# A change to a kernel

A Trainium2 kernel in raw Bass for eight cores. Each change is traced through the code before it is run; then its result is given, and at the end why.

## The inputs

The reference program's inputs, by name, type and shape, before any split over the cores:

~~~text
x: float32 [32, 64, 256]
ctx_512: float32 [32, 64, 64]
L0_attn_q_w: float32 [256, 256]
L0_attn_q_b: float32 [256]
L0_attn_k_w: float32 [256, 256]
L0_attn_k_b: float32 [256]
L0_attn_v_w: float32 [256, 256]
L0_attn_v_b: float32 [256]
L0_attn_o_w: float32 [256, 256]
L0_attn_o_b: float32 [256]
L0_xattn_q_norm_w: float32 [256]
L0_xattn_k_norm_w: float32 [64]
L0_xattn_w_out: float32 [256, 256]
L0_ffn_Wq: float32 [256, 256]
L0_ffn_Wk: float32 [256, 256]
L0_ffn_Wv: float32 [256, 256]
L0_ffn_Wo: float32 [256, 256]
L0_ffn_w_ln1: float32 [256]
L0_ffn_w_ln2: float32 [256]
L0_ffn_Wr: float32 [8, 256]
L0_ffn_Wg: float32 [8, 512, 256]
L0_ffn_Wu: float32 [8, 512, 256]
L0_ffn_Wd: float32 [8, 256, 512]
L1_attn_w_qkv: float32 [384, 256]
L1_attn_b_qkv: float32 [384]
L1_attn_w_out: float32 [256, 256]
L1_attn_b_out: float32 [256]
L1_xattn_Wq: float32 [2048, 256]
L1_xattn_w_kc_q: float32 [16, 128, 192]
L1_xattn_w_kc_kv: float32 [16, 128, 64]
L1_xattn_W_qr: float32 [16, 192, 64]
L1_xattn_W_kr: float32 [16, 64, 64]
L1_xattn_Wo: float32 [256, 2048]
L1_ffn_weight_up: float32 [1024, 256]
L1_ffn_weight_down: float32 [256, 1024]
L1_ffn_norm_weight: float32 [256]
L1_ffn_gamma: float32 [256]
~~~

## The kernel

This version passes the check below. Parts that the changes do not touch are left out, as marked.

~~~python
from collections import namedtuple
from contextlib import ExitStack
import math
import numpy as np
import concourse.bass as bass
from concourse import mybir
ALU = mybir.AluOpType
ACT = mybir.ActivationFunctionType
AX = mybir.AxisListType
F32 = mybir.dt.float32
BF16 = mybir.dt.bfloat16
F32R = mybir.dt.float32r
U32 = mybir.dt.uint32
CORES = 8
B, S, D = 32 // CORES, 64, 256
# ... lines 16 to 20 left out
E, I = 8, 512
# ... lines 22 to 54 left out
def shape_tables():
# ... lines 56 to 72 left out
    fold = [(0, 0), (1, 0), (1, 1), (2, 1)]
    out["mask_fold"] = np.stack([(t * P + r) // QH == 2 * p + h for t, p in fold for h in range(2)], 1)
# ... lines 75 to 82 left out
    def __init__(self, sem, base=0):
        self.sem, self.base = sem, base
# ... lines 85 to 90 left out
def wait_done(eng, sem, unit, times=1):
    eng.wait_ge(sem.sem, sem.base + (unit + 1) * times)
def wait_freed(eng, sem, unit, back, times=1):
# ... lines 94 to 98 left out
def decoder(nc, dram, out):
    with ExitStack() as ctx:
        def sbuf(name, shape, dt=F32):
            return ctx.enter_context(nc.sbuf_tensor(name, shape, dt))
        def signals_of(prefix, names):
            return {n: Signal(ctx.enter_context(nc.semaphore(f"{prefix}_{n}"))) for n in names.split()}
# ... lines 105 to 129 left out
        ps = ctx.enter_context(nc.psum_tensor("ps", [P, 8, 512], F32))
# ... lines 131 to 236 left out
        def dve_low_x(L, unit, slot):
            wait_done(nc.vector, L.s.xe, unit)
            own = slice(unit * P, (unit + 1) * P)
            nc.vector.tensor_tensor(XT_r[:, :, own], ps[:, unit, 0:KC * P].rearrange("p (k t) -> p k t", k=KC),
                                    x_high[:, :, own].bitcast(F32), ALU.subtract).then_inc(fold.x_low.sem, 1)
# ... lines 242 to 565 left out
        def latent_keys_pool():
            nc.gpsimd.wait_ge(fold.kv.sem, 4)
# ... lines 568 to 578 left out
        def latent_values_act():
            act, s = nc.scalar, latent.s
            act.wait_ge(s.zero.sem, s.zero.base + 1)
            act.wait_ge(fold.kv.sem, 4)
# ... lines 583 to 593 left out
        def keep_warm(bank, n):
            for _ in range(n):
                nc.tensor.matmul(ps[:, bank, :], ident_bf[:, :], causal[:, :], start=True, stop=True)
        def soft_pe(L):
            s, pe = L.s, nc.tensor
            def project(i, k):
# ... lines 600 to 602 left out
                if L.kind == "cross":
                    keep_warm(5, 2 if p else 18)
# ... lines 605 to 610 left out
                if L.kind == "self0":
                    if p == PAIRS - 1:
                        keep_warm(2, 2)
# ... lines 614 to 667 left out
                                           start=True, stop=True)
                        else:
                            for a in range(2):
                                n = b if L.kind == "cross" else 2 * a + b
                                mm = pe.matmul(score_banks(L, u)[rb, c, a * 256:(a + 1) * 256], qT[rc, slot, a, rb],
                                               kbd[rc, slot, n * 256:(n + 1) * 256], start=False, stop=True,
                                               skip_group_check=True)
                mm.then_inc(s.scored.sem, 1)
            def turn(i, k):
                u, us, p, slot, a = at(L, i, k)
                if L.kind == "latent":
                    wait_freed(pe, s.ptc0, u, 1)
                    keep_warm(2, (8, 0)[u])
                elif L.kind != "self1":
                    if u:
                        wait_done(pe, s.subbed, 0, 2)
                    keep_warm(turn_bank(L, u, 0), 2 - 2 * u)
                else:
                    wait_freed(pe, s.avT, u, 2)
                    if u == 0:
                        pe.wait_ge(fold.dve.sem, FOLD_WIDE)
                if L.kind == "self1":
                    wait_done(pe, s.exped, u)
                for half, copied, full in ((0, s.ptc0, s.pt0), (1, s.ptc1, s.pt1)):
                    if L.kind == "latent":
                        pe.wait_ge(s.normed.sem, s.normed.base + 2 * u + half + 1)
                    elif L.kind != "self1":
                        pe.wait_ge(s.exped.sem, s.exped.base + 2 * u + half + 1)
                    if L.kind in ("self1", "latent"):
                        wait_freed(pe, copied, u, 1)
                    for n in range(4):
                        mm = pe.transpose(ps[:, turn_bank(L, u, half), n * P:(n + 1) * P], sd[:, us, (4 * half + n) * P:(4 * half + n + 1) * P],
                                          T.ident)
                    mm.then_inc(full.sem, 1)
            def latent_values(i, k):
                u, us, p, slot, a_unit = at(L, i, k)
                wait_done(pe, s.ptc0, u)
                wait_done(pe, s.vbd, p)
                for c in range(2):
                    if c == 1:
                        wait_done(pe, s.ptc1, u)
                    wide = ps[:, VALUE_BANKS[u][c], :].rearrange("p (n b t) -> p n b t", n=4, b=2)
                    for b in range(2):
                        mm = pe.matmul(wide[:, :, b, :], vbd[:, slot, b * P:(b + 1) * P], pT[:, 4 * c:4 * c + 4, 64 * b:64 * b + 64],
                                       start=True, stop=True)
                    mm.then_inc(s.av.sem, 1)
            def values(i, k):
                u, us, p, slot, a_unit = at(L, i, k)
                if L.kind == "self1":
                    wait_freed(pe, s.normed, u, 1)
                wait_done(pe, s.vbd, p)
                wait_done(pe, s.ptc0, u)
                heads, (out_heads, width), turned_p = head_values(L, slot), head_sums(L, u), turned_exp(L, u)
                for n in range(8):
                    if n == 4:
                        wait_done(pe, s.ptc1, u)
                    c, a, g = n // 4, n // 2 % 2, n % 2
                    m = n if L.kind == "self1" else 4 * a + 2 * c + g
                    for b in range(2):
                        rb = slice(64 * b, 64 * b + 64)
                        mm = pe.matmul(out_heads[rb, m, :], turned_p[:, n, rb], heads[:, b, {"cross": g, "self0": n, "self1": n % 4}[L.kind], :],
                                       start=True, stop=True)
                mm.then_inc(s.av.sem, 1)
            def turn_heads(i, k):
                u, us, p, slot, a_unit = at(L, i, k)
                if L.kind != "self1":
                    wait_done(pe, s.subbed, PAIRS - 1, 2)
                elif u + 1 < 2 * PAIRS:
                    wait_done(pe, s.ptc0, u + 1)
                wait_freed(pe, s.avT, u, 1)
                wait_done(pe, s.normed, u)
                bank, wide = TURNED[L.kind]
                for at0 in range(0, wide, P):
                    mm = pe.transpose(ps[:, bank, at0:at0 + P], head_out[:, us, at0:at0 + P], T.ident)
                mm.then_inc(s.avt.sem, 1)
            def project_out(i, k):
                u, us, p, slot, a_unit = at(L, i, k)
                if a_unit != L.upp - 1:
                    return
                if L.kind == "latent":
# ... lines 748 to 754 stand in the diff
                if L.kind != "self1":
                    wait_done(pe, s.subbed, PAIRS - 1, 2)
                pairs = {"cross": [(avT[:, us, a], early.x_o, a) for a in range(2)],
                         "self0": [(avT[:, us, a], early.f_o, a) for a in range(2)],
                         "self1": [(avT[:, a, 0], l1a_w.a_o, a) for a in range(2)],
                         "latent": [(c_parts[p][:, a, n], None, (b, n)) for n in range(8) for a, b in PRODUCTS]}[L.kind]
                for n, (lhs, w, at0) in enumerate(pairs):
                    rhs = o_parts[:, at0[0], at0[1]] if w is None else w[:, at0 * D:(at0 + 1) * D]
                    mm = pe.matmul(ps[:, out_bank(L, p), 0:D], lhs, rhs, start=n == 0, stop=n == len(pairs) - 1)
                mm.then_inc(s.o.sem, 1)
            def turn_x(i, k):
                u, us, p, slot, a = at(L, i, k)
                if L.kind == "cross":
                    if p == PAIRS - 1:
                        return
                    keep_warm(3, 3)
# ... lines 771 to 777 stand in the diff
            if L.kind == "latent":
                run(pe, L, [(scores, g.scores), (turn, g.turn), (latent_values, g.turn), (project_out, g.out + 1)])
                return
            stages = [(scores, g.scores)] + ([(project, g.project)] if L.kind == "self1" else []) + ([(project_values, g.values_in)] if L.kind != "cross" else [])
            stages += [(turn, g.turn)] + (fold_stage(fold_pe, 0, FOLD_EARLY) if L.kind == "self1" else []) + [(turn_heads, g.out)]
            stages += [(values, g.turn), (project_out, g.out)]
            stages += [(turn_x, g.turn_x)] + (fold_stage(fold_pe, 1, FOLD_EARLY) if L.kind == "self1" else [(project, g.project)])
            run(pe, L, stages)
        def soft_act(L):
            s, act = L.s, nc.scalar
            def copy_xt(i, k):
                u, us, p, slot, a = at(L, i, k)
                if L.kind == "cross" and p == PAIRS - 1:
                    return
                if a == L.upp - 1:
                    act_copy_xt(L, p, slot)
            def split_ahead(i, k):
                if k == 0:
                    split_high_act(0, 2)
                    split_high_act(1, 0)
                else:
                    act.wait_ge(fold.kv.sem, 4)
                    split_high_act(1, 1)
                    split_high_act(1, 2)
            def copy_last_xt(i, k):
                if k == 0:
                    act_copy_xt(cross, PAIRS - 1, PAIRS - 1)
            def copy_qkv(i, k):
                u, us, p, slot, a = at(L, i, k)
                if a:
                    return
                wait_done(act, s.qk_t if L.kind == "cross" else s.qk_psum, p)
                wait_freed(act, s.scored, p, 2, L.upp)
                if L.kind in ("cross", "self0"):
                    act.activation(qT[:, slot], ps[:, q_bank(L, p), 0:256].rearrange("p (a t) -> p a t", a=2),
                                   ACT.Copy).then_inc(s.q.sem, 1)
                else:
                    for m in range(2):
                        ins = act.activation(qT[:, slot, m], ps[:, 6, m * P:(m + 1) * P], ACT.Identity, bias=SM.l1_qb[:, m:m + 1])
                    ins.then_inc(s.q.sem, 1)
                    wait_freed(act, s.kbd, p, 2)
                    act.activation(kT[:, slot, 0], ps[:, 6, 256:384], ACT.Identity, bias=SM.l1_kb).then_inc(s.k.sem, 1)
            def spread_v(i, k):
                u, us, p, slot, a = at(L, i, k)
                if L.kind == "self1":
                    return
                wait_freed(act, s.av, p, 2, 2 if L.kind == "latent" else 1)
                if L.kind == "self0":
                    wait_done(act, s.v_psum, p)
                wait_done(act, s.zero, 1)
                for b in range(2):
                    rb = slice(64 * b, 64 * b + 64)
                    for x in range(2):
                        rx = slice(64 * x, 64 * x + 64)
                        dst = head_values(L, slot)[rx, b, :, 16 * x:16 * x + 16].rearrange("p (c a g) d -> p c a g d", c=2, a=2)
                        src = ps[rb, 5, 256:512].rearrange("p (a c g x d) -> p a c g x d", a=2, c=2, g=2, x=2)
                        for c in range(2):
                            ins = act.activation(dst[:, c], src[:, :, c, :, x, :], ACT.Copy)
                ins.then_inc(s.vbd.sem, 1)
            def exponent(i, k):
                u, us, p, slot, a = at(L, i, k)
                if L.kind == "self1":
                    wait_done(act, s.subbed, u)
                    act.activation(sd[:, us], sd[:, us], ACT.Exp, scale=L.scale).then_inc(s.exped.sem, 1)
                    return
                for c in range(2):
                    act.wait_ge(s.subbed.sem, s.subbed.base + 2 * u + c + 1)
                    own = sd[:, us, c * 512:(c + 1) * 512]
                    act.activation(own, own, ACT.Exp, scale=L.scale).then_inc(s.exped.sem, 1)
            def square(i, k):
                u, us, p, slot, a = at(L, i, k)
                act_square(L, p, slot)
            def copy_pt(i, k):
                u, us, p, slot, a = at(L, i, k)
                wait_done(act, s.pt0, u)
                if L.kind == "self1":
                    wait_freed(act, s.av, u, 1)
                to = turned_exp(L, u)
                act.activation(to[:, 0:4], ps[:, turn_bank(L, u, 0), :].rearrange("p (n t) -> p n t", n=4), ACT.Copy).then_inc(s.ptc0.sem, 1)
                wait_done(act, s.pt1, u)
# ... lines 858 to 1079 left out
        def soft_pool(L):
# ... lines 1081 to 1083 left out
            if L.kind == "self0":
                pool.wait_ge(fold.kv.sem, 4)
# ... lines 1086 to 1335 left out
        PIECES = 3
        piece_of = lambda view, n: view[..., n * WE // PIECES:(n + 1) * WE // PIECES]
        def split_high_act(e, n):
            nc.scalar.wait_ge((ld.expert0, ld.expert1)[e % 2].sem, 16 * (e // 2) + 16)
            nc.scalar.activation(piece_of(w_parts[e % 2][:, 0], n), piece_of(raw[e % 2], n), ACT.Copy).then_inc(moe.w_high.sem, 1)
        def split_low(eng, done, e, n):
            eng.wait_ge(moe.w_high.sem, PIECES * e + n + 1)
            low, full, high = piece_of(w_parts[e % 2][:, 1], n), piece_of(raw[e % 2], n), piece_of(w_parts[e % 2][:, 0], n).bitcast(F32)
            shares = 2 if done is moe.w_low_pool else 1
            for m in range(shares):
                own = slice(m * WE // PIECES // shares, (m + 1) * WE // PIECES // shares)
                ins = eng.tensor_tensor(low[:, own], full[:, own], high[:, own], ALU.subtract)
            ins.then_inc(done.sem, 1)
        def moe_pool():
            pool = nc.gpsimd
            pool.wait_ge(moe.gap.sem, 1)
            pool.tensor_tensor(share[:, 0], tst[:, 9:10].broadcast_to([P, PAIRS]), share[:, 0], ALU.pow).then_inc(moe.ex.sem, 1)
            pool.wait_ge(moe.cw.sem, 1)
            for e in range(E):
                if e >= 2:
                    pool.wait_ge(moe.acc.sem, PAIRS * (e - 1))
                pool.tensor_copy(cwe[:, e % 2], cw[:, e]).then_inc(moe.cwe.sem, 1)
                if e >= 2:
                    pool.wait_ge(moe.down.sem, PAIRS * (e - 1))
                    split_low(pool, moe.w_low_pool, e, 2)
                if 1 <= e < E - 1:
                    split_low(pool, moe.w_low_pool, e + 1, 0)
                if e < 2:
                    ternary_scale_pool(e)
        norm = named(stats=Signal(moe.top.sem, PAIRS), aggr=Signal(moe.idx.sem, PAIRS), eps=Signal(moe.gap.sem, 1),
                     rstd=Signal(moe.ex.sem, 1), x=Signal(lin.s.an.sem, PAIRS), xtr=Signal(lin.s.atr.sem, PAIRS), **signals_of("norm", "table"),
                     xe=Signal(lin.s.anT.sem, PAIRS))
        norm_stats = stat[:, 0:PAIRS * 6].rearrange("p (t n) -> p t n", t=PAIRS)
        norm_moments = stat[:, 96:96 + 2 * PAIRS].rearrange("p (t n) -> p t n", t=PAIRS)
        norm_rstd = stat[:, 128:128 + PAIRS]
        def norm_dve():
            dve = nc.vector
            for p in range(PAIRS):
                dve.bn_stats(norm_stats[:, p], X[:, p, :]).then_inc(norm.stats.sem, 1)
            for p in range(PAIRS):
                dve.wait_ge(norm.stats.sem, norm.stats.base + p + 1)
                dve.bn_aggr(norm_moments[:, p], norm_stats[:, p]).then_inc(norm.aggr.sem, 1)
            dve.wait_ge(norm.aggr.sem, norm.aggr.base + PAIRS)
            dve.tensor_scalar(norm_rstd, norm_moments[:, :, 1], LN_EPS, None, ALU.add).then_inc(norm.eps.sem, 1)
            dve.wait_ge(norm.rstd.sem, norm.rstd.base + 1)
            for p in range(PAIRS):
                dve.tensor_scalar(X[:, p, :], X[:, p, :], norm_moments[:, p, 0:1], norm_rstd[:, p:p + 1], ALU.subtract,
                                  ALU.mult).then_inc(norm.x.sem, 1)
        def norm_pool():
            nc.gpsimd.wait_ge(norm.eps.sem, norm.eps.base + 1)
            nc.gpsimd.tensor_tensor(norm_rstd, norm_rstd, T.negsq.broadcast_to([P, PAIRS]), ALU.pow).then_inc(norm.rstd.sem, 1)
        def norm_pe():
            for n in range(FOLD_EARLY):
                fold_pe(n)
            keep_warm(1, 2)
            for n in range(PAIRS // 2):
                for q in range(2):
                    nc.tensor.wait_ge(norm.x.sem, norm.x.base + 2 * n + q + 1)
                    for kc in range(KC):
                        at0 = kc * 2 * P + q * P
                        mm = nc.tensor.transpose(ps[:, n, at0:at0 + P], X[:, 2 * n + q, kc * P:(kc + 1) * P], T.ident)
                mm.then_inc(norm.xtr.sem, 1)
        def norm_act():
            for n in range(FOLD_EARLY):
                fold_act(n)
            nc.scalar.activation(tst[:, 8:9], tst[:, 7:8], ACT.Exp).then_inc(norm.table.sem, 1)
            for n in range(PAIRS // 2):
                nc.scalar.wait_ge(norm.xtr.sem, norm.xtr.base + n + 1)
                nc.scalar.activation(XT[:, :, 2 * n * P:2 * (n + 1) * P], ps[:, n, :].rearrange("p (k t) -> p k t", k=KC),
                                     ACT.Copy).then_inc(norm.xe.sem, 1)
        fold = named(**signals_of("fold", "psum act dve kv"), low=Signal(lin.s.low.sem, 2 * PAIRS),
                     x_low=Signal(lin.s.vb.sem, PAIRS))
        lw = part(big, LATENT)
        fold_q = mid_r[:, :].rearrange("p (a k n) -> p a k n", a=2, k=KC)
        fold_s = [v.rearrange("p (g x n c) -> p g x n c", g=4, x=2, n=4)
                  for v in (big_r[:, 8192:12288], big_r[:, 4096:8192])]
        fold_s_full = big[:, 4096:8192].rearrange("p (g x n c) -> p g x n c", g=4, x=2, n=4)
        TILE_PAIRS = [(0, 0), (1, 0), (1, 1), (2, 1)]
        steps = [("q", h) for h in range(H1)] + [("o", n) for n in range(8)] + [("s", n) for n in range(8)]
        FOLD_BANKS = (4, 5, 2, 3)
# ... lines 1416 to 1422 stand in the diff
                first += [first[-1] + turn[0], first[-1] + sum(turn)]
            stages = []
            for lag in range(0, len(FOLD_TURNS), 2 * PAIRS):
                def stage(i, k, lag=lag):
                    turn = lag + 2 * PAIRS * i + k
                    if turn < len(FOLD_TURNS):
                        for n in range(max(done, first[2 * turn + place]), first[2 * turn + place + 1]):
                            do(n)
                stages.append((stage, lag))
            return stages
        def fold_pe(n):
            pe = nc.tensor
            kind, at0 = steps[n]
            bank = fold_bank(n)
            if at0 == 0:
                for load in {"q": (ld.latent_q, ld.latent_kq), "o": (ld.latent_o,), "s": (ld.latent_s,)}[kind]:
                    pe.wait_ge(load.sem, 16)
            if n >= 4:
                pe.wait_ge(fold.dve.sem, n - 3 if n < FOLD_WIDE + 2 else n - 1)
            if kind == "q":
                for kc in range(KC):
                    mm = pe.matmul(bank[:, kc * QC:(kc + 1) * QC], lw.wq[:, at0 * D + kc * P:at0 * D + (kc + 1) * P],
                                   lw.wkcq[:, at0 * QC:(at0 + 1) * QC], start=True, stop=True)
            elif kind == "s":
                g, x = at0 // 2, at0 % 2
                for m, (t, pair) in enumerate(TILE_PAIRS):
                    row = x * H1 * QH + (3 * g + t) * P
                    mm = pe.matmul(bank[:, m * P:(m + 1) * P], lw.wqr[0:KV, row:row + P],
                                   lw.wkr[0:KV, (4 * g + 2 * pair) * KV:(4 * g + 2 * pair + 2) * KV], start=True, stop=True)
            else:
                c, hp = at0 // 4, at0 % 4
                for x in range(2):
                    h = 2 * (2 * hp + x) + c
                    mm = pe.matmul(bank[64 * x:64 * x + 64, 0:D], lw.wkckv[:, h * KV:(h + 1) * KV], lw.wo[:, h * D:(h + 1) * D],
                                   start=True, stop=True)
            mm.then_inc(fold.psum.sem, 1)
        def fold_places(n):
            kind, at0 = steps[n]
            bank = fold_bank(n)
            if kind == "q":
                parts = [mid_r[:, a * 6144:(a + 1) * 6144].rearrange("p (k x n) -> p k x n", k=KC, x=2)[:, :, :, at0 * QH:(at0 + 1) * QH]
                         for a in range(2)]
                return parts, bank[:, 0:KC * QC].rearrange("p (k x n) -> p k x n", k=KC, x=2)
            return [o_parts[:, a, at0] for a in range(2)], bank[:, 0:D]
        def fold_act(n):
            act = nc.scalar
            kind, at0 = steps[n]
            if kind == "s":
                act.wait_ge(fold.dve.sem, n + 1)
                act.activation(fold_s[0][:, at0 // 2, at0 % 2], fold_s_full[:, at0 // 2, at0 % 2], ACT.Copy).then_inc(fold.act.sem, 1)
            else:
                parts, full = fold_places(n)
                act.wait_ge(fold.psum.sem, n + 1)
                act.activation(parts[0], full, ACT.Copy).then_inc(fold.act.sem, 1)
        def fold_dve(n):
            dve = nc.vector
            kind, at0 = steps[n]
            if kind == "s":
                dve.wait_ge(fold.psum.sem, n + 1)
                dve.tensor_tensor(fold_s_full[:, at0 // 2, at0 % 2].rearrange("p n (x c) -> p (n x) c", x=2),
                                  fold_bank(n).rearrange("p (m c) -> p m c", m=8),
                                  T.mask_fold[:, :, None].broadcast_to([P, 8, KV]), ALU.mult).then_inc(fold.dve.sem, 1)
            else:
                parts, full = fold_places(n)
                dve.wait_ge(fold.act.sem, n + 1)
                dve.tensor_tensor(parts[1], full, parts[0].bitcast(F32), ALU.subtract).then_inc(fold.dve.sem, 1)
        def fold_low_pool(n):
            kind, at0 = steps[n]
            if kind == "s":
                nc.gpsimd.wait_ge(fold.act.sem, n + 1)
                nc.gpsimd.tensor_tensor(fold_s[1][:, at0 // 2, at0 % 2], fold_s_full[:, at0 // 2, at0 % 2],
                                        fold_s[0][:, at0 // 2, at0 % 2].bitcast(F32), ALU.subtract).then_inc(fold.low.sem, 1)
        def rotate_kv_dve():
            dve = nc.vector
            t1 = mid[:, 2048:2048 + PAIRS * KV].rearrange("p (t n) -> p t n", t=PAIRS)
            t2 = mid[:, 3072:3072 + PAIRS * KV].rearrange("p (t n) -> p t n", t=PAIRS)
            dve.wait_ge(ld.small.sem, 16)
            dve.wait_ge(ld.cols.sem, 16)
            dve.tensor_tensor(t1, ctx_tok[:, :, :], T.cos64[:, None, :].broadcast_to([P, PAIRS, KV]), ALU.mult).then_inc(fold.kv.sem, 1)
            for x in range(2):
                dst, src = slice(32 * x, 32 * x + 32), slice(32 - 32 * x, 64 - 32 * x)
                dve.tensor_tensor(t2[:, :, dst], ctx_tok[:, :, src], T.sin64[:, None, dst].broadcast_to([P, PAIRS, 32]),
                                  ALU.mult).then_inc(fold.kv.sem, 1)
            dve.wait_ge(fold.kv.sem, 3)
            dve.tensor_tensor(ctx_tok[:, :, :], t1, t2, ALU.add).then_inc(fold.kv.sem, 1)
        turned = work[:, 0:12 * GT].rearrange("p (b n t) -> p b n t", b=3, n=4)
        rotated = [t.rearrange("p (a n x t) -> p a n x t", a=2, n=3, x=2) for t in (big_r[:, 0:12 * GT], work_r[:, 4672:4672 + 12 * GT])]
        rope_q = T.rope_q.rearrange("p (n t s) -> p n t s", n=4, t=3)
        def latent_scores_pe(p, heads):
            banks = score_banks(latent, p)
            for b in range(2):
                rb = slice(64 * b, 64 * b + 64)
                for c in range(2):
                    rc = slice(64 * c, 64 * c + 64)
                    for h in heads:
                        mm = nc.tensor.matmul(banks[rb, c, h * 64:(h + 1) * 64], qts[rc, h, p * P + 64 * b:p * P + 64 * b + 64],
                                              latent_k[rc, p, rb], start=True, stop=True)
            return mm
        def query_pe():
            pe = nc.tensor
# ... lines 1523 to 1534 stand in the diff
                            for kc in range(KC):
                                at0 = x * H1 * QH + (3 * k + t) * P
                                mm = pe.matmul(ps[:, 2 * t + x, 0:GT], fold_q[:, a, kc, at0:at0 + P],
                                               (x_high, XT_r)[b][:, kc, bass.ds(i * GT, GT)], start=y + kc == 0, stop=y + kc == 3)
                    mm.then_inc(qry.q.sem, 1)
            def to_keys(i, k):
                u = 4 * i + k
                if k == 3:
                    pe.wait_ge(qry.out.sem, 4)
                    pe.wait_ge(qry.mult.sem, 3 * u + 1)
                    pe.wait_ge(key_turn.copied.sem, 1)
                    latent_scores_pe(0, range(4))
                pe.wait_ge(fold.act.sem, H1 + 8 + 2 * k + 2)
                pe.wait_ge(fold.low.sem, fold.low.base + 2 * k + 2)
                for pair in range(2):
                    if u:
                        pe.wait_ge(qry.out.sem, 2 * (u - 1) + pair + 1)
                    pe.wait_ge(qry.low.sem, qry.low.base + 3 * u + 2 + pair)
                    terms = [(x, m, t) for m, (t, q) in enumerate(TILE_PAIRS) if q == pair for x in range(2)]
                    for n, (x, m, t) in enumerate(terms):
                        for y, (a, b) in enumerate(PRODUCTS):
                            mm = pe.matmul(ps[:, 6 + pair, 0:GT], fold_s[a][:, k, x, m], rotated[k % 2][:, b, t, x], start=n + y == 0,
                                           stop=n + y == 5)
                    mm.then_inc(qry.t.sem, 1)
            pipelined(pe, TOK // GT, 4, [(make, 0), (to_keys, 1)])
        def wait_rotated_freed(eng, u, t):
            if u >= 2:
                eng.wait_ge(qry.t.sem, 2 * (u - 1) - (1 if t == 0 else 0))
        def query_dve():
            dve = nc.vector
            def low(j):
                u, t = j // 3, j % 3
                wait_rotated_freed(dve, u, t)
                wait_done(dve, qry.high, j)
                dve.tensor_tensor(rotated[u % 2][:, 1, t], turned[:, t, 0::2], rotated[u % 2][:, 0, t].bitcast(F32), ALU.subtract).then_inc(qry.low.sem, 1)
            steps_of_query = 4 * (TOK // GT) * 3
            for j in range(steps_of_query + 2):
                if j < steps_of_query:
                    k, t = j // 3 % 4, j % 3
                    wait_done(dve, qry.q, j)
                    wait_freed(dve, qry.low, j, 3)
                    halves_in = ps[:, 2 * t:2 * t + 2, 0:GT].rearrange("p x (b s) -> p x b s", s=S)
                    for n in range(2):
                        table = rope_q[:, 2 * n:2 * n + 2, t, None, :].broadcast_to([P, 2, GT // S, S])
                        ins = dve.tensor_tensor(turned[:, t, 2 * n:2 * n + 2].rearrange("p x (b s) -> p x b s", s=S), halves_in, table, ALU.mult)
                    ins.then_inc(qry.mult.sem, 1)
                if j >= 2:
                    low(j - 2)
        def query_pool():
            pool = nc.gpsimd
            def combine(i, k):
                u = 4 * i + k
                for t in range(3):
                    j = 3 * u + t
                    b = t
                    wait_done(pool, qry.mult, j)
                    pool.tensor_tensor(turned[:, b, 0::2], turned[:, b, 0::2], turned[:, b, 1::2], ALU.add).then_inc(qry.add.sem, 1)
            pipelined(pool, TOK // GT, 4, [(combine, 0)])
        def query_act():
            act = nc.scalar
            def high(u, t):
                wait_rotated_freed(act, u, t)
                wait_done(act, qry.add, 3 * u + t)
                act.activation(rotated[u % 2][:, 0, t], turned[:, t, 0::2], ACT.Copy).then_inc(qry.high.sem, 1)
            def copy(u, pair):
                wait_done(act, qry.t, 2 * u + pair)
                act.activation(qts[:, 2 * u + pair], ps[:, 6 + pair, 0:GT], ACT.Copy).then_inc(qry.out.sem, 1)
            for u in range(4):
                high(u, 0)
                high(u, 1)
                if u:
                    copy(u - 1, 0)
                high(u, 2)
                if u:
                    copy(u - 1, 1)
            for pair in range(2):
                copy(3, pair)
        tern = sems("tern", "sums total mean inv scaled up down gs")
        ffn_raw = big[:, 12288:16384]
        fw = part(ffn_raw, FFN)
# ... lines 1615 to 1727 left out
        def ffn_pe():
# ... lines 1729 to 1731 left out
            def turn_x(p, slot, quad):
                wait_freed(pe, s.xe, p, 1)
                if p:
                    keep_warm(5, 3)
# ... lines 1736 to 1739 left out
            def up(p, slot, quad):
                wait_freed(pe, s.exped, p, 1, 2)
                if p:
                    keep_warm(0, 1)
# ... lines 1744 to 1838 left out
        def _(pe):
# ... lines 1840 to 1846 left out
            keep_warm(1, 4)
# ... lines 1848 to 1852 left out
            keep_warm(1, 2)
# ... lines 1854 to 1949 left out
~~~

## The check

Each version is built for the chip and then run in the instruction-level simulator with its race detector on. The run must end, and the outputs must be finite and agree with the reference within bounds. A version can fail by a data race, a semaphore race, a deadlock, NaN or inf, wrong values, a read of memory that it has not written, or a refusal by the build. The simulator fills memory that was never written with NaN and refuses most reads of bytes that still belong to an earlier tile.

## Change 1, to the kernel above

~~~diff
--- before.py
+++ after.py
@@ -748,7 +748,7 @@
                     wait_done(pe, c_low, u, 2)
                 else:
                     if L.kind == "self1" and p == PAIRS - 1:
-                        keep_warm(3, 6)
+                        keep_warm(3, 2)
                     wait_done(pe, s.avT, u)
                 if L.kind != "latent":
                     wait_freed(pe, s.y, p, 1)
@@ -771,7 +771,7 @@
                 if L.kind == "self0":
                     keep_warm(2, 3)
                 if L.kind == "self1" and p == PAIRS - 1:
-                    keep_warm(3, 11)
+                    keep_warm(3, 4)
                 if a == L.upp - 1:
                     pe_transpose_x(L, p, slot)
             g = L.lags
@@ -1416,7 +1416,7 @@
         FOLD_WIDE, FOLD_EARLY = 12, 4
         def fold_bank(n):
             return ps[:, FOLD_BANKS[n % 4 if n < FOLD_WIDE else n % 2], :]
-        FOLD_TURNS = [(2, 2), (3, 3), (2, 2), (2, 2), (2, 2), (2, 2), (3, 3)]
+        FOLD_TURNS = [(2, 2), (3, 3), (2, 2), (2, 2), (2, 2), (2, 2), (1, 1), (0, 2), (0, 2)]
         def fold_stage(do, place, done=0):
             first = [0]
             for turn in FOLD_TURNS:
@@ -1523,12 +1523,13 @@
             def make(i, k):
                 u = 4 * i + k
                 if k == 0:
-                    keep_warm(5, 4)
                     pe.wait_ge(fold.act.sem, H1)
                     pe.wait_ge(fold.dve.sem, H1)
                     pe.wait_ge(fold.x_low.sem, fold.x_low.base + PAIRS)
                 for t in range(3):
                     j = 3 * u + t
+                    if u == 0 and t == 2:
+                        pe.wait_ge(fold.dve.sem, 32)
                     wait_freed(pe, qry.mult, j, 3)
                     for x in range(2):
                         for y, (a, b) in enumerate(PRODUCTS):
~~~

### Trace

1. Hunks, in diff order.
   - `project_out`, self1, last pair: `keep_warm(3, 6)` becomes `keep_warm(3, 2)`, on PSUM bank 3.
   - `turn_x`, self1, last pair: `keep_warm(3, 11)` becomes `keep_warm(3, 4)`, also on bank 3.
   - `FOLD_TURNS`: the last turn `(3, 3)` becomes `(1, 1), (0, 2), (0, 2)`. This touches banks 4 and 5, `fold.psum`, `fold.dve`, `fold.act`, `fold.low`, and the stage lags.
   - `make`: `keep_warm(5, 4)` goes, and a wait for `fold.dve` at 32 comes in before unit 0, t = 2.

2. Warm counts. `keep_warm` carries no increment, sets no `mm` of its callers and uses `start=True, stop=True`, so `mm` and every later `then_inc` are unaffected. Bank 3 serves fold steps n = 3, 7, 11 only, since from n = 12 `fold_bank` takes `n % 2`, that is banks 4 and 5. The edited calls keep their place and only write fewer times. No new access arises.

3. Does the new list cover every step? `steps` has H1 + 16 entries. `mid_r` halves hold 6144 = KC·2·H1·QH with KC = 2, so H1·QH = 1536. `mask_fold` makes three tiles hold four heads, so QH = 96 and H1 = 16, giving 32 steps. The old turns sum to 4+6+4+4+4+4+6 = 32. The new ones give cumulative ends 4, 10, 14, 18, 22, 26, 28, 30, 32. The total agrees, and the constant 32 in the new wait equals the final `fold.dve` value: one increment per step, q, o and s alike.

4. Stages. B = 4 and S = 64 give PAIRS = 2, so lags step by 4: formerly 0 and 4, now 0, 4 and 8. `turn = lag + 2 * PAIRS * i + k`: lag 0 runs turns 0–3, lag 4 runs 4–7, lag 8 runs turn 8, and k = 1..3 gives 9–11, rejected by `turn < len(FOLD_TURNS)`. The index `first[2 * turn + place + 1]` at turn 8, place 1 is `first[18]`; `first` has 1 + 18 = 19 entries, so it is in range. The default `lag=lag` binds each closure. `done` = 4 skips only n = 0..3, issued in `norm_pe`. The body of `run` is left out; lag 4 already reached past the four units.

5. Fold bank reuse. n = 28 waits for `fold.dve` ≥ 27 (n = 26, bank 4, read). n = 29 waits for 28, n = 30 for 29, n = 31 for 30. Each wait names the previous reader of that bank. At s steps ACT reads `fold_s_full` in SBUF, not PSUM. These edges close.

6. Can the delayed steps wedge? PE place 1 at turn 7 issues 28 and 29; DVE's `fold_dve(28)` waits for `fold.psum` ≥ 29 and then frees bank 4. ACT waits for `fold.dve` ≥ n + 1, Pool for `fold.act` ≥ n + 1. That chain is acyclic in itself. The risk is DVE placing a fold ahead of work that PE's `turn_x` needs in the same turn. DVE's stage list is left out, so this stays open, though place 1 already held steps in turns 0–6.

7. Can query matmuls meet late folds in PSUM? `make` t = 0 writes banks 0 and 1; `dve_low_x` reads these, and the wait on `fold.x_low` for PAIRS covers both units. t = 1 writes banks 2 and 3; their last fold readers are n = 10 and 11, and `fold.dve` ≥ H1 = 16 covers them. t = 2 writes banks 4 and 5, last read by n = 30 and 31; `fold.dve` ≥ 32 covers both. Later units reach t = 2 after that wait on the same queue. The removed warm-up would have written bank 5 before this wait.

8. Does the new wait block its own producer? PE issues folds 28–31 in the self1 run, before `query_pe` unless an omitted call order differs. DVE's fold 31 needs only `fold.psum` 32. DVE needs no t = 2 result to reach it if its folds precede `query_dve`; `query_dve` itself contains no fold. No cycle is visible.

9. SBUF. `fold_s` occupies `big` 4096–12288; `rotated[0]` is `big_r` 0–3072 (GT ≤ TOK = 256), so they do not overlap. Could `rotated[0]` overwrite `lw` weights still read by fold 31? ACT's first write waits for `qry.add`, from `qry.mult`, from `qry.q` 1, incremented by a matmul later than fold 31; the Trainium skill's TensorE page states that matmuls complete in program order. `to_keys` waits for `fold.act` up to H1 + 16 and for `low` up to base + 8, so late parts are covered.

10. Late self1 stages sharing banks 4 or 5 in turns 7 and 8 depend on `out_bank` and `TURNED`, which are left out; nothing printed shows a clash. The riskiest new access is the t = 2 matmul into banks 4 and 5 beside DVE's last fold reads; `pe.wait_ge(fold.dve.sem, 32)` closes it. No printed line yields a fault, so the forecast is a pass, with the unseen DVE stage order and self1 banks as the remaining risk.

Verdict before the run: it passes the check (chance of passing: 77 in 100).

### Result

The version passed the check. It also gave the right result on a Trainium2 chip.

## Why change 1 passed

A near version failed with a data race:

~~~text
PsumBankConflict: PSUM bank conflict (core 0): PE WRITE(ps) and the earlier DVE READ(ps) both use PSUM bank 4, partitions 0-31, and nothing orders them: the earlier instruction is DVE instruction #281 and engine PE is only synchronized with DVE instructions through #280.
Prior Instruction I-3457 : DVE TensorTensor wait:S[fold_psum]>=31 out=[dt.float32@big_set+7168:[[16384, 128], [1, 512]]] in=[dt.float32@ps_set+2048:[[4096, 128], [1, 512]], dt.float32@tables_set+447:[[1223, 128], [1, 8], [0, 64]]] op=AluOpType.mult  update:S[fold_dve]++1
[cut]
~~~

From that version to this one:

~~~diff
--- before.py
+++ after.py
@@ -1529,4 +1529,6 @@
                 for t in range(3):
                     j = 3 * u + t
+                    if u == 0 and t == 2:
+                        pe.wait_ge(fold.dve.sem, 32)
                     wait_freed(pe, qry.mult, j, 3)
                     for x in range(2):
~~~

The place most easily broken is query unit 0 at t = 2. `ps[:, 2 * t + x, 0:GT]` then writes banks 4 and 5, which fold steps n = 30 and 31 use last; `fold_dve` reads them out on DVE. PE's own fold wait reaches too little: before n = 31 it asks for `n - 1` = 30, which covers n = 0 to 29.

The near version lacks only the two added lines. Its message names a DVE multiply that waits for `fold_psum` ≥ 31, so n = 30, reading `ps_set+2048`, which is bank 4 (4 × 512), while PE is synchronized only through the instruction before it. The waits it kept, `fold.act` ≥ H1, `fold.dve` ≥ H1 and `fold.x_low`, therefore did not cover n = 30. `pe.wait_ge(fold.dve.sem, 32)` covers n = 30 and n = 31; the bank 5 pair is not named and likely needs it too.

The rule comes from the Trainium skill's PSUM page and the message: two engines may not be unordered on one bank and quadrant. Before the change the same `make` lines had no such wait; the folds ended at turn 6, and the `fold.x_low` wait likely came after them. Removing `keep_warm(5, 4)` also matters, since it wrote bank 5 before any of these waits; keeping it was not run.

The trace in hindsight. The forecast was right, and step 7 decided it: banks 4 and 5 were last read by n = 30 and 31, and `fold.dve` ≥ 32 covers both. Step 10 named the same access as riskiest.

One side remark is loose. Step 6 says "place 1 already held steps in turns 0–6", but turn 0's place 1 holds n = 2 and 3, which PE's `FOLD_EARLY` = 4 skips, so PE issues there only in turns 1–6; whether DVE's stage runs them in turn 0 is not printed.

Steps 4, 6, 8 and 10 rested on left-out lines: the body of `run`, DVE's stage order, the call order, and the self1 banks. For this version the pass settles the possible wedge in step 6, the wait cycle in step 8 and the bank clash in step 10, in the simulator; the chip run also gave the right result.

To carry over. When a change moves PSUM-evacuating work later, list the banks the next phase writes and check that its waits reach the count of the last reader of each bank, or of a later compute instruction of that reader's engine, not only an earlier count of the same semaphore.
